# A change to a kernel

A Trainium2 kernel in raw Bass. Each change is traced through the code before it is run; then its result is given, and at the end why.

## The inputs

From the reference program:

~~~python
kernel_name = 'mk_decoder_preln_d4_seqx_r8_79ee2e'
~~~

The reference program's inputs, by name, type and shape:

~~~text
x: float32 [16, 128, 256]
ctx_1024: float32 [16, 128, 128]
fside_BxSx2_0: float32 [16, 128, 2]
mask_BxS2_bf1: bool [16, 128]
L0_attn_q_w: float32 [256, 256]
L0_attn_q_b: float32 [256]
L0_attn_k_w: float32 [256, 256]
L0_attn_k_b: float32 [256]
L0_attn_v_w: float32 [256, 256]
L0_attn_v_b: float32 [256]
L0_attn_o_w: float32 [256, 256]
L0_attn_o_b: float32 [256]
L0_xattn_Wq: float32 [256, 256]
L0_xattn_Wkv: float32 [128, 512]
L0_xattn_Wout: float32 [256, 256]
L0_xattn_bout: float32 [256]
L0_ffn_lut: float32 [16]
L0_ffn_gate_idx: int32 [688, 256]
L0_ffn_up_idx: int32 [688, 256]
L0_ffn_down_idx: int32 [256, 688]
L1_attn_Wq: float32 [256, 256]
L1_attn_bq: float32 [256]
L1_attn_Wk: float32 [256, 64]
L1_attn_bk: float32 [64]
L1_attn_Wv: float32 [256, 64]
L1_attn_bv: float32 [64]
L1_attn_Wo: float32 [64, 256]
L1_attn_bo: float32 [256]
L1_xattn_Wq: float32 [256, 2048]
L1_xattn_Wk: float32 [128, 1024]
L1_xattn_Wv: float32 [128, 1024]
L1_xattn_Wo: float32 [2048, 256]
L1_ffn_router_w: float32 [32, 256]
L1_ffn_e_bias: float32 [32]
L1_ffn_W_gate: float32 [32, 256, 128]
L1_ffn_W_up: float32 [32, 256, 128]
L1_ffn_W_down: float32 [32, 128, 256]
L1_ffn_shared_gate: float32 [256, 256]
L1_ffn_shared_up: float32 [256, 256]
L1_ffn_shared_down: float32 [256, 256]
L2_attn_Wq: float32 [256, 256]
L2_attn_bq: float32 [256]
L2_attn_Wk: float32 [64, 256]
L2_attn_bk: float32 [64]
L2_attn_Wv: float32 [64, 256]
L2_attn_bv: float32 [64]
L2_attn_Wo: float32 [256, 256]
L2_attn_bo: float32 [256]
L2_attn_q_gain: float32 [16]
L2_xattn_Wq: float32 [256, 256]
L2_xattn_bq: float32 [256]
L2_xattn_Wk: float32 [128, 256]
L2_xattn_bk: float32 [256]
L2_xattn_Wv: float32 [128, 256]
L2_xattn_bv: float32 [256]
L2_xattn_Wkv_dca: float32 [128, 512]
L2_xattn_bkv_dca: float32 [512]
L2_xattn_qn_w: float32 [16]
L2_xattn_qn_b: float32 [16]
L2_xattn_kn_w: float32 [16]
L2_xattn_kn_b: float32 [16]
L2_xattn_kn_dca_w: float32 [16]
L2_xattn_kn_dca_b: float32 [16]
L2_xattn_Wo: float32 [256, 256]
L2_xattn_bo: float32 [256]
L2_ffn_w_router: float32 [256, 8]
L2_ffn_w1: float32 [8, 256, 176]
L2_ffn_w2: float32 [8, 176, 256]
L2_ffn_w3: float32 [8, 256, 176]
L2_ffn_ws1: float32 [256, 352]
L2_ffn_ws2: float32 [352, 256]
L2_ffn_ws3: float32 [256, 352]
L3_attn_w_qkv: float32 [6144, 256]
L3_attn_w_out: float32 [256, 2048]
L3_xattn_Wq: float32 [256, 2048]
L3_xattn_Wk: float32 [128, 2048]
L3_xattn_Wv: float32 [128, 2048]
L3_xattn_Wo: float32 [2048, 256]
L3_xattn_gq: float32 [128]
L3_xattn_gk: float32 [128]
L3_ffn_router_weight: float32 [16, 256]
L3_ffn_e_bias: float32 [16]
L3_ffn_w_up: float32 [16, 256, 128]
L3_ffn_w_down: float32 [16, 128, 256]
L3_ffn_shared_up: float32 [256, 512]
L3_ffn_shared_down: float32 [512, 256]
~~~

## The kernel

This version passes the check below. Parts that the changes do not touch are left out, as marked.

~~~python
from contextlib import ExitStack
import numpy as np
import concourse.bass as bass
from concourse import mybir
ALU = mybir.AluOpType
ACT = mybir.ActivationFunctionType
AX = mybir.AxisListType
F32 = mybir.dt.float32
BF16 = mybir.dt.bfloat16
F16 = mybir.dt.float16
I32 = mybir.dt.int32
P = 128
NB = 16
D = 256
KD = D // P
DCTX = 128
GRP = 4
# ... lines 18 to 20 left out
FREQ = (1.0, 0.01)
# ... lines 22 to 27 stand in the diff
def held(eng, sem, value):
    if not isinstance(value, int) or value > SPARE:
        eng.wait_ge(sem, value)
def pick(ap, i):
    return ap[:, bass.ds(i, 1)]
class Layer:
    def __init__(self, nc, name):
        self.nc, self.name, self.stack, self.sems = nc, name, ExitStack(), []
    def __enter__(self):
        return self
    def sb(self, name, shape, dtype=F32):
        return self.stack.enter_context(self.nc.sbuf_tensor(f"{self.name}_{name}", shape, dtype))
    def sem(self, name):
        s = self.nc.alloc_semaphore(f"{self.name}_{name}")
        self.sems.append(s)
        return s
# ... lines 44 to 49 left out
class Core:
    def __init__(self, nc, ctx, consts):
        self.nc = nc
        sb = lambda n, s, d=F32: ctx.enter_context(nc.sbuf_tensor(n, s, d))
        self.x = sb("x_res", [P, NB, D])
        self.ident = sb("ident", [P, P])
# ... lines 56 to 63 stand in the diff
    arrived = nc.alloc_semaphore(f"{name}_weights_in")
    views, todo = [], []
    for source, rows, shape in parts:
        n = int(np.prod(shape))
        flat = arena[0:rows, at:at + n]
        names = " ".join(f"d{i}" for i in range(len(shape)))
        sizes = {f"d{i}": s for i, s in enumerate(shape)}
        views.append(flat.rearrange(f"p ({names}) -> p {names}", **sizes))
        todo.append((flat, source))
        at += n
    def fetch(sp):
# ... lines 75 to 81 stand in the diff
            @block.sync
            def _(sp):
                sp.dma_start(core.x[:, :, :], x_in.rearrange("b p d -> p b d")).then_inc(loaded, 16)
                sp.dma_start(core.ident[:, :], ident_in).then_inc(loaded, 16)
# ... lines 86 to 91 stand in the diff
                nc.vector.memset(core.minus_half[:, :], -0.5)
                nc.vector.memset(core.w_scale[:, :], W_SCALE)
def store_result(nc, core, out):
    with Layer(nc, "end") as L:
        stored = L.sem("stored")
        with nc.Block() as block:
            @block.sync
            def _(sp):
                sp.dma_start(out.rearrange("b p d -> p b d"), core.x[:, :, :]).then_inc(stored, 16)
                sp.wait_ge(stored, 16)
def top_first(nc, dve, v, k, n, iota, work, sel):
    eq, top = work["eq"], work["top"]
    rows = v.shape[1]
    wide = [P, rows, n]
    for r in range(k):
# ... lines 107 to 119 left out
        else:
# ... lines 121 to 127 stand in the diff
    experts = router["experts"] if router else 0
    placed = router["placed"] if router else None
    with Layer(nc, name) as L:
        sb, sem = L.sb, L.sem
        def room(n, shape, dtype=F32):
# ... lines 133 to 140 left out
        room.at = 0
# ... lines 142 to 147 left out
        xnT = [room(f"xnT{i}", [P, KD, NB * P], F16) for i in range(2)]
# ... lines 149 to 160 left out
        b_g, b_u, b_y = core.bank[0:2], core.bank[2:4], core.bank[4:8]
        var_ready, rstd_ready, xn_ready = sem("var_ready"), sem("rstd_ready"), sem("xn_ready")
        turned, xnT_ready, xg_ready = sem("turned"), sem("xnT_ready"), sem("xg_ready")
        xh_ready = sem("xh_ready")
        logits_made, logits_kept, scored = sem("logits_made"), sem("logits_kept"), sem("scored")
        combined, router_in = sem("combined"), sem("router_in")
        wi_loaded = [sem(f"wi_loaded{u}") for u in range(2)]
        wd_loaded = [sem(f"wd_loaded{u}") for u in range(2)]
        gu_made, act_done, h_made, hi_ready, h_ready, y_made, y_added, w_split = (sem(n) for n in (
            "gu_made", "act_done", "h_made", "hi_ready", "h_ready", "y_made", "y_added", "w_split"))
        picked, counted, hi_made = sem("picked"), sem("counted"), sem("hi_made")
        with nc.Block() as block:
            @block.sync
            def _(sp):
# ... lines 175 to 180 left out
                if router:
                    sp.dma_start(wr[:, :, :], router["w"].rearrange("(k p) e -> p k e", k=KD)
                                 ).then_inc(router_in, 16)
# ... lines 184 to 191 stand in the diff
                            sp.wait_ge(w_split, 2 * i + u - 1)
                            load(2 * i + u, u)
            @block.vector
            def _(dve):
# ... lines 196 to 242 left out
                def second_half(f, g):
                    dve.wait_ge(hi_ready, f + 1)
                    nc.vector.tensor_tensor(h16[g % 2][1][:, :], h[g % 2][:, :], h16[g % 2][0][:, :], ALU.subtract
                                            ).then_inc(h_ready, 1)
# ... lines 247 to 271 left out
            def _(pool):
                for g in range(NG):
                    at = slice(GRP * g, GRP * g + GRP)
                    pool.wait_ge(var_ready, g + 1)
                    nc.gpsimd.tensor_tensor(rstd[:, at], var[:, at], core.minus_half[:, 0:GRP], ALU.pow
                                            ).then_inc(rstd_ready, 1)
                def split(n, i, u):
                    if not (isinstance(n, int) and n < 2):
                        pool.wait_ge(y_made, nth(4 * (n - 2) + 3))
                    for loaded, w, (hi, lo) in ((wi_loaded, wi[u][:, :, :, :], [t[:, :, :, :] for t in wi16[u]]),
                                                (wd_loaded, wd[u][:, :], [t[:, :] for t in wd16[u]])):
                        pool.wait_ge(loaded[u], 16 * (i + 1))
                        up = core.w_scale[0:w.shape[0], :]
                        for _ in range(len(w.shape) - 2):
                            up = up.unsqueeze(1)
                        nc.gpsimd.tensor_tensor(w, w, up.to_broadcast(list(w.shape)), ALU.mult)
                        pool.drain()
                        nc.gpsimd.tensor_scalar(hi, w, 1.0, 1.0, ALU.mult, ALU.mult)
# ... lines 290 to 301 stand in the diff
                    act_.sem_inc(sm, SPARE)
                for g in range(NG):
# ... lines 304 to 315 left out
                    nc.scalar.copy(xnT[0][:, :, 512 * g:512 * g + 512], xg[g % 2][:, :, :]).then_inc(xh_ready, 1)
# ... lines 317 to 320 left out
                def activate(f, g):
                    act_.wait_ge(gu_made, nth(f))
                    nc.scalar.activation(s[g % 2][:, :], b_g[g % 2][0:width, :], ACT.Silu if gated else ACT.Relu,
                                         scale=1.0 / W_SCALE).then_inc(act_done, 1)
# ... lines 325 to 411 left out
    wide = [P, NB, experts]
# ... lines 413 to 487 left out
        at, step = 0, 1
# ... lines 489 to 513 left out
    def __init__(self, L, experts):
        self.places = L.sb("places", [P, NB, experts])
        self.weights = L.sb("weights", [P, NB, experts])
        self.x_hi = L.sb("x_hi", [P, NB, D], F16)
        self.x_lo = L.sb("x_lo", [P, NB, D], F16)
# ... lines 519 to 522 left out
        sb, sem = L.sb, L.sem
        two = lambda n, shape, t=F32: [sb(f"{n}{u}", shape, t) for u in range(2)]
# ... lines 525 to 539 left out
        b_x, b_h, b_y, b_out = core.bank[0:2], core.bank[2:4], core.bank[4:6], core.bank[6:8]
        tables_in, begun = sem("tables_in"), sem("begun")
# ... lines 542 to 564 left out
            def _(sp):
                sp.dma_start(place_iota[:, :], tables[0]).then_inc(tables_in, 16)
                sp.dma_start(token_iota[:, :], tables[1]).then_inc(tables_in, 16)
                for u in range(2):
                    sp.dma_start(facts[u][:, :, :].rearrange("p b i -> p (b i)"), tables[2]).then_inc(tables_in, 16)
                def load(e, u):
                    sp.dma_start(wi[u].rearrange("p a k w -> p (a k w)"),
                                 w_in[bass.ds(e, 1), :, :].rearrange("a p w -> (a p) w")
                                 ).then_inc(wi_loaded[u], 16)
                    sp.dma_start(wd[u], w_down[bass.ds(e, 1), :, :].rearrange("a p w -> (a p) w")
                                 ).then_inc(wd_loaded[u], 16)
                load(0, 0)
                load(1, 1)
                with sp.Fori(1, experts // 2) as i:
                    for u in range(2):
                        done(sp, y_made, 2 * i + u - 2)
                        load(2 * i + u, u)
            @block.tensor
            def _(pe):
                def fetch(e, u):
                    done(pe, sel_ready, e)
                    done(pe, xT_kept, e - 2)
                    for k in range(KD):
                        for b in range(NB):
                            for i, part in enumerate((placed.x_hi, placed.x_lo)):
                                nc.tensor.matmul(b_x[u][:, capacity * k:capacity * (k + 1)],
                                                 part[:, b, P * k:P * k + P], sel[u][:, b, :],
                                                 start=(b + i == 0), stop=(b == NB - 1 and i == 1))
                    at = KD * capacity
                    for b in range(NB):
                        last = nc.tensor.matmul(b_x[u][0:capacity, at:at + 3], sel[u][:, b, :],
                                                facts[u][:, b, :], start=(b == 0), stop=(b == NB - 1))
                    last.then_inc(fetched, 1)
# ... lines 598 to 729 left out
def behind(b, u, c, k, chunks):
    db, cc = divmod(c - k, chunks)
    if isinstance(b, int) and not 0 <= b + db < NB:
        return None
    return b + db, (u + db) % 2, cc, chunks * (b + db) + cc
def run_slots(eng, slot, chunks, peeled, extra):
# ... lines 736 to 741 left out
                slot(2 * i + u, u, c)
# ... lines 743 to 756 stand in the diff
        pe.sem_inc(self.turned, SPARE)
    def prime_act(self, act):
        act.sem_inc(self.kept, SPARE)
# ... lines 760 to 772 left out
    def normalise(self, dve, b):
        dve.wait_ge(self.rstd_ready, b + 1)
        dve.wait_ge(self.turned, nth(b - 1))
        self.nc.vector.tensor_scalar(self.xn[:, :], pick(self.core.x[:, :, :], b), self.mv[0][:, 0:1],
                                     self.rstd[:, 0:1], ALU.subtract, ALU.mult).then_inc(self.xn_ready, 1)
    def turn(self, pe, b):
        pe.wait_ge(self.xn_ready, b + 1)
        pe.wait_ge(self.kept, nth(b - 1))
        for k in range(KD):
            last = self.nc.tensor.transpose(self.bank[:, P * k:P * k + P], self.xn[:, P * k:P * k + P],
                                            self.core.ident[:, :])
        last.then_inc(self.turned, 1)
    def keep(self, act, b, u, users):
# ... lines 786 to 806 stand in the diff
        if prep != "direct":
            q_tok, k_tok = sb("q_tok", [P, 512]), sb("k_tok", [P, 512])
        if prep == "rope":
            qa, qb, ka, kb = (sb(n, [P, 512]) for n in ("qa", "qb", "ka", "kb"))
            cos, sin = sb("cos", [P, P]), sb("sin", [P, P])
        if prep == "rms":
            q_sq, k_sq = sb("q_sq", [P, 512]), sb("k_sq", [P, 512])
            ss, rr = sb("ss", [P, 2 * HC]), sb("rr", [P, 2 * HC])
            gains, gain = sb("gains", [P, 2]), sb("gain", [P, 1])
        if mask is not None:
            mrow_u8, mcol_u8 = sb("mrow_u8", [1, NB * P], mybir.dt.uint8), sb("mcol_u8", [P, NB], mybir.dt.uint8)
            mrow, mcol = sb("mrow", [1, NB * P], BF16), sb("mcol", [P, NB])
            one_row = sb("one_row", [1, P], BF16)
            mask_set = sem("mask_set")
            mrow_b = [sb(f"mrow_b{u}", [1, HC, P], BF16) for u in range(2)]
# ... lines 822 to 830 stand in the diff
             "q_made", "k_made", "v_made", "q_parts", "k_parts", "sq_ready", "ss_ready", "rr_ready",
             "k_ready", "q_turned", "turned", "qT_kept", "kT_kept", "v_kept", "s_made", "d_ready", "e_ready",
             "sum_ready", "p_ready", "p_turned", "pT_kept", "o_made", "oT_kept", "y_made", "y_added"))
        heads = lambda ap, n=HC: ap.rearrange("p (h w) -> p h w", h=n)
        wide = [P, HC, P]
        with nc.Block() as block:
            @block.sync
            def _(sp):
                if prep == "rope":
                    sp.dma_start(cos[:, :], tables[0]).then_inc(tables_in, 16)
                    sp.dma_start(sin[:, :], tables[1]).then_inc(tables_in, 16)
                elif prep == "rms":
                    sp.dma_start(gains[:, 0:1], tables[0].rearrange("(p o) -> p o", o=1)).then_inc(tables_in, 16)
                    sp.dma_start(gains[:, 1:2], tables[1].rearrange("(p o) -> p o", o=1)).then_inc(tables_in, 16)
                else:
                    sp.dma_start(mrow_u8[:, :], mask[0]).then_inc(tables_in, 16)
                    sp.dma_start(mcol_u8[:, :], mask[1]).then_inc(tables_in, 16)
                if ctxT is not None:
                    def load(b, u):
                        sp.dma_start(cT[u][:, :], ctxT[bass.ds(b, 1), :, :].rearrange("a p t -> (a p) t")
# ... lines 851 to 858 stand in the diff
                            sp.wait_ge(v_made, nth(NC * (2 * i + u - 2) + NC - 1))
                            load(2 * i + u, u)
            @block.tensor
            def _(pe):
# ... lines 863 to 869 stand in the diff
# ... lines 870 to 875 left out
                def project_out(it):
                    b, u, c, f = it
                    pe.wait_ge(oT_kept, nth(f))
# ... lines 879 to 887 stand in the diff
# ... lines 888 to 890 left out
                    if after_norm is not None:
                        pe.wait_ge(norm.kept, nth(after_norm))
# ... lines 893 to 903 left out
                def heads_out(it):
                    b, u, c, f = it
                    pe.wait_ge(pT_kept, nth(f))
                    pe.wait_ge(v_kept, nth(f))
                    pe.wait_ge(oT_kept, nth(f - 1))
                    for j in range(HC):
                        at = P * (j * KC // HC)
                        last = nc.tensor.matmul(b_o[:, P * j:P * j + P], v[c][:, at:at + P],
                                                pT[:, P * j:P * j + P], start=True, stop=True)
                    last.then_inc(o_made, 1)
                def scores(it):
# ... lines 915 to 923 left out
                    for j in range(HC):
                        at = P * (j * KC // HC)
                        last = nc.tensor.matmul(b_s[:, P * j:P * j + P], qT[c % 2][:, P * j:P * j + P],
                                                kT[c % 2][:, at:at + P], start=mask is None,
                                                stop=mask is None or j == HC - 1)
                    last.then_inc(s_made, 1)
# ... lines 930 to 938 stand in the diff
                        held(pe, k_ready, f)
# ... lines 940 to 956 stand in the diff
                    if prep == "direct":
                        pe.wait_ge(kT_kept, nth(f - 1))
                    else:
# ... lines 960 to 987 stand in the diff
                    if pr:
                        turn_probs(pr)
# ... lines 990 to 1000 left out
                    if c == 2 and behind(b, u, c, 0, NC):
                        if sc and prep != "direct":
                            pe.wait_ge(kT_kept, nth(sc[3]))
# ... lines 1004 to 1010 left out
            def _(dve):
                for s in (d_ready, oT_kept, y_added, ss_ready):
# ... lines 1013 to 1033 stand in the diff
                    nc.vector.tensor_reduce(smax[:, :], heads(b_s[:, :]), AX.X, ALU.max)
# ... lines 1035 to 1044 left out
                def rotate(made, bank, a, b_, parts, it):
                    b, u, c, f = it
                    dve.wait_ge(made, f + 1 if made is q_made else nth(f))
# ... lines 1048 to 1050 left out
                    half = [P, HC, P // 2]
# ... lines 1052 to 1103 left out
            def _(act):
# ... lines 1105 to 1107 left out
                act.wait_ge(tables_done, 1)
                def keep_probs(it):
                    b, u, c, f = it
# ... lines 1111 to 1116 stand in the diff
                    act.wait_ge(s_made, nth(f - 2))
                    bank = b_q if prep == "direct" else b_t
# ... lines 1119 to 1121 left out
                    else:
                        nc.scalar.copy(qT[c % 2][:, :], bank[:, :]).then_inc(qT_kept, 1)
                def keep_k(it, made):
# ... lines 1125 to 1127 left out
                    bank = b_k if prep == "direct" else b_t
                    nc.scalar.copy(kT[c % 2][:, :], bank[:, 0:KC * P]).then_inc(kT_kept, 1)
                def keep_v(it):
# ... lines 1131 to 1133 left out
                    if mask is not None:
                        if c == 0:
                            act.wait_ge(mask_set, b + 1)
# ... lines 1137 to 1143 stand in the diff
                    act.wait_ge(p_turned, nth(f - 2))
                    nc.scalar.activation(prob[c % 2][:, :], dif[c % 2][:, :], ACT.Exp, scale=scale
                                         ).then_inc(e_ready, 1)
                def square(it):
# ... lines 1148 to 1162 stand in the diff
                    if proj and prep == "direct":
                        keep_q(proj, q_made, proj[3] + 1)
                        keep_k(proj, k_made)
# ... lines 1166 to 1171 stand in the diff
                        keep_v(proj)
                run_slots(act, slot, NC, 1, K_O)
            @block.gpsimd
            def _(pool):
# ... lines 1176 to 1194 left out
                def slot(b, u, c):
# ... lines 1196 to 1201 stand in the diff
                        rsqrt(proj)
                    if sc:
                        divide(sc)
                run_slots(pool, slot, NC, 1, K_O)
def small_attention_layer(nc, core, name, weights, loaded, kind, scale, tables, ctxT=None):
    HC = 4
    HD = {"axial": 8}.get(kind, 16)
    H = {"axial": 32, "summed": 4}.get(kind, 16)
    NC = H // HC
    R = HC * HD
    NF = -(-H * HD // P)
    F = H * HD // NF
    causal = kind in ("summed", "grouped")
    split = kind == "split"
    W = (HD + 1) * (2 if split else 1)
    K_PROJ, K_S = NC, 2 * NC + (NC > 1)
    K_P, K_O = (K_S + 1, K_S + 1) if NC == 1 else (K_S + 2, K_S + 3)
    K_T, K_Y = K_O + 1, K_O + 2
# ... lines 1220 to 1222 left out
    wq, wkv, wo = weights["q"], weights.get("kv"), weights["o"]
    with Layer(nc, name) as L:
        sb, sem = L.sb, L.sem
        b_s, b_p, b_q, b_kv, b_t1, b_t2, b_o = (core.bank[0:2], core.bank[2], core.bank[3], core.bank[4],
                                                core.bank[5], core.bank[6], core.bank[7])
        norm = Norm(nc, core, L, b_q)
        qT = [sb(f"qT{u}", [P, NF, P]) for u in range(2)]
# ... lines 1230 to 1233 left out
        prob = [sb(f"prob{i}", [P, HC, P]) for i in range(2)]
# ... lines 1235 to 1239 left out
        oT = sb("oT", [P, NF, P])
# ... lines 1241 to 1254 left out
            whole, angles_ready = sb("whole", [P, NB, HD], I32), sem("angles_ready")
# ... lines 1256 to 1264 left out
        tables_in, tables_done, ctx_zeroed = sem("tables_in"), sem("tables_done"), sem("ctx_zeroed")
# ... lines 1266 to 1270 left out
        wide = [P, HC, P]
        MAIN = P - 16
        parts = ((0, MAIN), (MAIN, P)) if split else ((0, P),)
# ... lines 1274 to 1528 left out
                    nc.vector.tensor_tensor(a, x, consts["cos"][:, :].unsqueeze(1).to_broadcast([P, 20, HD]), ALU.mult)
# ... lines 1530 to 1539 left out
                    nc.vector.tensor_tensor(ss[:, :], rr[:, :], consts["gain"][:, :], ALU.mult)
# ... lines 1541 to 1719 left out
            def _(pool):
                def rsqrt(b):
                    pool.wait_ge(ss_ready, nth(b))
                    nc.gpsimd.tensor_tensor(rr[:, :], ss[:, :], core.minus_half[:, 0:n_rr], ALU.pow).then_inc(rr_ready, 1)
                def slot(b, u, c):
                    pj = behind(b, u, c, K_PROJ, NC)
                    if pj and c == 0 and kind in ("grouped", "split"):
                        rsqrt(pj[0])
                    if c == 0 and behind(b, u, c, 0, NC):
                        norm.rsqrt(pool, b)
                run_slots(pool, slot, NC, peeled, K_Y)
class LookUp:
    ENTRIES = 16
    def __init__(self, nc, core, L, indices, table, out):
        self.nc, self.cols = nc, indices.shape[1] // NB
        self.source, self.table_in, self.out = indices, table, out
        n = NB * self.cols
        shape = lambda ap: ap.rearrange("p (b w) -> p b w", b=NB)
        self.indices = shape(core.far[:, 0:n].bitcast(I32))
        self.values = shape(core.far[:, n:2 * n])
        self.table = L.sb("table", [P, self.ENTRIES])
        self.index = L.sb("index", [P, 1, self.cols], BF16)
        self.hits = [L.sb(f"hits{i}", [P, 1, self.cols], BF16) for i in range(6)]
        self.loaded, self.decoded, self.stored = L.sem("lut_loaded"), L.sem("lut_decoded"), L.sem("lut_stored")
# ... lines 1744 to 1765 left out
        slices = self.out.shape[0]
# ... lines 1767 to 1769 left out
def linear_attention_layer(nc, core, name, weights, loaded, tables, look_up):
    H, HD, EPS = 16, 16, 1e-6
    HF = P // HD
    KVW = P + HF
    wqk, wv, wo = weights
    K_PROJ, K_KV, K_OUT, K_Y = 1, 2, 3, 4
    peeled = 3
    with Layer(nc, name) as L:
        sb, sem = L.sb, L.sem
        b_qk, b_v, b_x, b_t, b_kv, b_o, b_ot, b_y = core.bank
        norm = Norm(nc, core, L, b_x)
# ... lines 1781 to 1784 left out
        qT = [sb(f"qT{u}", [P, KD, P]) for u in range(2)]
        kv = sb("kv", [P, KD, KVW])
        den, o_tok, oT, yb = sb("den", [P, KD, HF]), sb("o_tok", [P, D]), sb("oT", [P, KD, P]), sb("yb", [P, D])
        consts = {n: sb(f"t_{n}", [P, w]) for n, (w, _) in tables.items()}
        tables_in, tables_done = sem("tables_in"), sem("tables_done")
# ... lines 1790 to 1795 left out
            def _(sp):
                for n, (_, src) in tables.items():
                    sp.dma_start(consts[n][:, :], src).then_inc(tables_in, 16)
                decode.load(sp)
                decode.store(sp)
# ... lines 1801 to 1956 left out
            def _(pool):
                def slot(b, u, c):
                    if behind(b, u, c, 0, 1):
                        norm.rsqrt(pool, b)
                run_slots(pool, slot, 1, peeled, K_Y)
# ... lines 1962 to 2004 left out
    mask = i["mask_BxS2_bf1"].view(np.uint8)
# ... lines 2006 to 2054 left out
    return {k: np.ascontiguousarray(v) for k, v in a.items()}
# ... lines 2056 to 2070 stand in the diff
            (a["l0x_q"], P, (KD, D)), (a["l0x_kv"], P, (1, 512)), (a["l0x_o"], P, (KD, D))))
        l1a_w, l1a_in, l1a_fetch = claim(nc, core, core.near, 4096, "l1a", (
            (a["l1a_q"], P, (KD, 384)), (a["l1a_o"], 64, (1, D))))
        l2a_w, l2a_in, l2a_fetch = claim(nc, core, core.near, 5120, "l2a", (
            (a["l2a_q"], P, (KD, 384)), (a["l2a_o"], P, (KD, D))))
        l2x_w, l2x_in, l2x_fetch = claim(nc, core, core.near, 6400, "l2x", (
# ... lines 2077 to 2079 left out
        l0f_w = nc.dram_tensor("l0f_w", (8, P, 344 + D), F32).ap()
        small = {
# ... lines 2082 to 2098 left out
            "l2x": (dict(zip(("q", "kv", "o"), l2x_w)), l2x_in, "split", 0.25, {
# ... lines 2100 to 2102 left out
                "affine_w": ([P, 32], F32, [(main, bc("l2x_w1", P - 16)), (dca, bc("l2x_w2", 16))]),
# ... lines 2104 to 2135 stand in the diff
                    placed = Placed(between, 32)
                    ffn_layer(nc, core, name, a["l1f_in"][32:, :, :], a["l1f_down"][32:, :, :], 128, "silu",
# ... lines 2138 to 2140 left out
                                         (a["place_iota"], a["token_iota"], a["token_number"]))
# ... lines 2142 to 2152 stand in the diff
    import concourse.bacc as bacc
# ... lines 2154 to 2162 left out
~~~

## The check

Each version is built for the chip and then run in the instruction-level simulator with its race detector on. The run must end, and the outputs must be finite and agree with the reference within bounds. A version can fail by a data race, a semaphore race, a deadlock, NaN or inf, wrong values, a read of memory that it has not written, or a refusal by the build. The simulator fills memory that was never written with NaN and refuses most reads of bytes that still belong to an earlier tile.

## Change 1, to the kernel above

~~~diff
--- before.py
+++ after.py
@@ -22,6 +22,7 @@
 NEG = -1e30
 W_SCALE = 256.0
 HALVES = ((0, 0), (0, 1), (1, 0))
+PIECE = 1024
 SPARE = 2
 def nth(k):
     return k + 1 + SPARE
@@ -56,8 +57,8 @@
         self.ones = sb("ones", [P, P])
         self.minus_half = sb("minus_half", [P, 32])
         self.w_scale = sb("w_scale", [P, 1])
-        self.far = sb("far", [P, 16384])
-        self.near = sb("near", [P, 12288])
+        self.far = sb("far", [P, 17 * PIECE])
+        self.near = sb("near", [P, 13 * PIECE])
         self.arrived = {}
         self.bank = [ctx.enter_context(nc.psum_tensor(f"bank{i}", [P, 512], F32)) for i in range(8)]
 def claim(nc, core, arena, at, name, parts):
@@ -75,7 +76,36 @@
         for flat, source in todo:
             sp.dma_start(flat, source).then_inc(arrived, 16)
     return views, (arrived, 16 * len(parts)), fetch
-def load_constants(nc, core, x_in, ident_in, prefetch=()):
+class SplitWeights:
+    def __init__(self, nc, arena, name, parts):
+        self.nc, self.arena = nc, arena
+        self.arrived = nc.alloc_semaphore(f"{name}_weights_in")
+        self.todo, self.weights, at = [], [], 0
+        for source, shape in parts:
+            n = shape[0] * shape[1]
+            self.todo.append((arena[:, PIECE + at:PIECE + at + n], source))
+            self.weights.append(lambda k, c, w, half, at=at, width=shape[1]: self.halves(at + width * k + c, w, half))
+            at += n
+        self.pieces = at // PIECE
+    def fetch(self, sp):
+        for place, source in self.todo:
+            sp.dma_start(place, source).then_inc(self.arrived, 16)
+    def halves(self, at, w, half):
+        k, c = divmod(at, PIECE)
+        piece = self.arena[:, PIECE * k:PIECE * k + PIECE].bitcast(F16)
+        return piece[:, PIECE * half + c:PIECE * half + c + w]
+    def split(self, pool, k):
+        if k == 0:
+            pool.wait_ge(self.arrived, 16 * len(self.todo))
+        w = self.arena[:, PIECE * (k + 1):PIECE * (k + 2)]
+        hi, lo = (self.halves(PIECE * k, PIECE, i) for i in range(2))
+        self.nc.gpsimd.tensor_scalar(w, w, W_SCALE, 1.0, ALU.mult, ALU.mult)
+        pool.drain()
+        self.nc.gpsimd.tensor_scalar(hi, w, 1.0, 1.0, ALU.mult, ALU.mult)
+        pool.drain()
+        self.nc.gpsimd.tensor_tensor(lo, w, hi, ALU.subtract)
+        pool.drain()
+def load_constants(nc, core, x_in, ident_in, prefetch=(), to_split=()):
     with Layer(nc, "begin") as L:
         loaded = L.sem("loaded")
         with nc.Block() as block:
@@ -86,6 +116,11 @@
                 for fetch in prefetch:
                     fetch(sp)
                 sp.wait_ge(loaded, 32)
+            @block.gpsimd
+            def _(pool):
+                for weights in to_split:
+                    for k in range(weights.pieces):
+                        weights.split(pool, k)
             @block.vector
             def _(dve):
                 nc.vector.memset(core.ones[:, :], 1.0)
@@ -121,7 +156,7 @@
             nc.vector.tensor_tensor(sel, sel, eq, ALU.add)
         nc.vector.scalar_tensor_tensor(v, eq, NEG, v, ALU.mult, ALU.add)
     dve.drain()
-def ffn_layer(nc, core, name, w_in, w_down, width, act, router=None, per=1, prefetch=()):
+def ffn_layer(nc, core, name, w_in, w_down, width, act, router=None, per=1, split_ahead=()):
     gated = act == "silu"
     slices = w_in.shape[0]
     halves = 2 if gated else 1
@@ -184,8 +219,8 @@
                     router["load"](sp, L, router_in)
                 load(0, 0)
                 load(1, 1)
-                for fetch in prefetch:
-                    fetch(sp)
+                for ahead in split_ahead:
+                    ahead.fetch(sp)
                 if slices > 2:
                     with sp.Fori(1, slices // 2) as i:
                         for u in range(2):
@@ -290,12 +325,12 @@
                         pool.drain()
                         nc.gpsimd.tensor_tensor(lo, w, hi, ALU.subtract)
                     pool.drain().then_inc(w_split, 1)
-                for n in range(2):
-                    split(n, 0, n)
-                if slices > 2:
-                    with pool.Fori(1, slices // 2) as i:
-                        for u in range(2):
-                            split(2 * i + u, i, u)
+                pieces = [(ahead, k) for ahead in split_ahead for k in range(ahead.pieces)]
+                per_slice = -(-len(pieces) // (slices - 2)) if pieces else 0
+                for n in range(slices):
+                    split(n, n // 2, n % 2)
+                    for ahead, k in pieces[per_slice * max(n - 2, 0):per_slice * max(n - 1, 0)]:
+                        ahead.split(pool, k)
             @block.scalar
             def _(act_):
                 for sm in (act_done,) + (() if gated else (h_made,)):
@@ -743,14 +778,19 @@
     for f in range(NB * chunks, NB * chunks + extra):
         slot(f // chunks, (f // chunks) % 2, f % chunks)
 class Norm:
-    def __init__(self, nc, core, L, bank):
-        self.nc, self.core, self.bank = nc, core, bank
+    def __init__(self, nc, core, L, bank, halves=False):
+        self.nc, self.core, self.bank, self.halves = nc, core, bank, halves
         self.stats = L.sb("ln_stats", [P, 6])
         self.mv = [L.sb(f"ln_mv{u}", [P, 2]) for u in range(2)]
         self.var = L.sb("ln_var", [P, 1])
         self.rstd = L.sb("ln_rstd", [P, 1])
         self.xn = L.sb("ln_xn", [P, D])
-        self.xnT = [L.sb(f"ln_xnT{u}", [P, KD, P]) for u in range(2)]
+        if halves:
+            self.whole = L.sb("ln_whole", [P, KD, P])
+            self.xnT = [[L.sb(f"ln_xnT{u}{i}", [P, KD, P], F16) for i in range(2)] for u in range(2)]
+            self.hi_kept, self.split = L.sem("xnT_hi_kept"), L.sem("xnT_split")
+        else:
+            self.xnT = [L.sb(f"ln_xnT{u}", [P, KD, P]) for u in range(2)]
         self.var_ready, self.rstd_ready = L.sem("ln_var_ready"), L.sem("ln_rstd_ready")
         self.xn_ready, self.turned, self.kept = L.sem("xn_ready"), L.sem("xn_turned"), L.sem("xnT_kept")
     def prime_pe(self, pe):
@@ -786,21 +826,35 @@
         act.wait_ge(self.turned, nth(b))
         for sem, value in users:
             act.wait_ge(sem, value)
-        self.nc.scalar.copy(self.xnT[u][:, :, :].rearrange("p k t -> p (k t)"), self.bank[:, 0:D]
-                            ).then_inc(self.kept, 1)
-def wide_attention_layer(nc, core, name, wq, wk, wv, wo, loaded, kv_heads, prep, scale, ctxT=None,
-                         tables=None, mask=None, prefetch=()):
+        if self.halves:
+            if not (isinstance(b, int) and b < 1):
+                act.wait_ge(self.split, b)
+            self.nc.scalar.copy(self.whole[:, :, :].rearrange("p k t -> p (k t)"), self.bank[:, 0:D]
+                                ).then_inc(self.kept, 1)
+            act.drain()
+            self.nc.scalar.copy(self.xnT[u][0][:, :, :], self.whole[:, :, :]).then_inc(self.hi_kept, 1)
+        else:
+            self.nc.scalar.copy(self.xnT[u][:, :, :].rearrange("p k t -> p (k t)"), self.bank[:, 0:D]
+                                ).then_inc(self.kept, 1)
+    def second_half(self, pool, b, u):
+        pool.wait_ge(self.hi_kept, b + 1)
+        self.nc.gpsimd.tensor_tensor(self.xnT[u][1][:, :, :], self.whole[:, :, :], self.xnT[u][0][:, :, :],
+                                     ALU.subtract).then_inc(self.split, 1)
+def wide_attention_layer(nc, core, name, weights, kv_heads, prep, scale, ctxT=None,
+                         tables=None, mask=None):
     HC = 4
     NC = 4
     KC = kv_heads // NC
     K_PROJ, K_S, K_P, K_O = NC, NC + 1, NC + 3, NC + 4
+    wq, wk, wv, wo = weights
     with Layer(nc, name) as L:
         sb, sem = L.sb, L.sem
         b_q, b_k, b_v, b_s, b_p, b_o, b_y, b_t = core.bank
-        norm = Norm(nc, core, L, b_t)
+        norm = Norm(nc, core, L, b_t, halves=True)
         two = lambda n, w=512: [sb(f"{n}{i}", [P, w]) for i in range(2)]
         v = [sb(f"v{c}", [P, KC * P]) for c in range(NC)]
-        qT, kT, dif, prob, oT = two("qT"), two("kT", KC * P), two("dif"), two("prob"), two("oT")
+        qT, kT, dif, prob = two("qT"), two("kT", KC * P), two("dif"), two("prob")
+        oT = [[sb(f"oT{u}{i}", [P, 512], F16) for i in range(2)] for u in range(2)]
         pT = sb("pT", [P, 512])
         smax, ssum = sb("smax", [P, HC]), sb("ssum", [P, HC])
         srec = two("srec", HC)
@@ -822,9 +876,12 @@
             mcol_b = [sb(f"mcol_b{u}", [P, 1]) for u in range(2)]
         if ctxT is not None:
             cT = two("cT", P)
+            cT16 = [[sb(f"cT16{u}{i}", [P, P], F16) for i in range(2)] for u in range(2)]
+            ctx_hi, ctx_split = sem("ctx_hi"), sem("ctx_split")
             ctx_in = [sem(f"ctx_in{u}") for u in range(2)]
-        tables_in, tables_done = sem("tables_in"), sem("tables_done")
-        n_tables = 0
+        tables_in, tables_done, o_hi = sem("tables_in"), sem("tables_done"), sem("o_hi")
+        if prep == "direct":
+            scale = scale / W_SCALE ** 2
         (q_made, k_made, v_made, q_parts, k_parts, sq_ready, ss_ready, rr_ready, k_ready, q_turned, turned,
          qT_kept, kT_kept, v_kept, s_made, d_ready, e_ready, sum_ready, p_ready, p_turned, pT_kept,
          o_made, oT_kept, y_made, y_added) = (sem(n) for n in (
@@ -851,8 +908,6 @@
                                      ).then_inc(ctx_in[u], 16)
                     load(0, 0)
                     load(1, 1)
-                for fetch in prefetch:
-                    fetch(sp)
                 if ctxT is not None:
                     with sp.Fori(1, NB // 2) as i:
                         for u in range(2):
@@ -863,7 +918,6 @@
                 norm.prime_pe(pe)
                 for s in (v_made, k_made, turned, s_made, p_turned, o_made):
                     pe.sem_inc(s, SPARE)
-                pe.wait_ge(loaded[0], loaded[1])
                 pe.wait_ge(tables_done, 1)
                 def turn_probs(it):
                     b, u, c, f = it
@@ -879,9 +933,10 @@
                     if c == 0:
                         pe.wait_ge(y_added, nth(b - 1))
                     for j in range(HC):
-                        last = nc.tensor.matmul(b_y[:, 0:D], oT[c % 2][:, P * j:P * j + P],
-                                                wo[:, HC * c + j, :], start=(c == 0 and j == 0),
-                                                stop=(c == NC - 1 and j == HC - 1))
+                        for p, q in HALVES:
+                            last = nc.tensor.matmul(b_y[:, 0:D], oT[c % 2][q][:, P * j:P * j + P],
+                                                    wo(HC * c + j, 0, D, p), start=(c + j + p + q == 0),
+                                                    stop=(c == NC - 1 and j == HC - 1 and p == 1))
                     if c == NC - 1:
                         last.then_inc(y_made, 1)
                 def turn_q(it, after_norm):
@@ -930,9 +985,9 @@
                 def project_q(it):
                     b, u, c, f = it
                     if c == 0:
-                        pe.wait_ge(norm.kept, nth(b))
+                        pe.wait_ge(norm.split, b + 1)
                         if ctxT is not None:
-                            pe.wait_ge(ctx_in[u], ctx_turn(b))
+                            pe.wait_ge(ctx_split, b + 1)
                     if prep == "direct":
                         pe.wait_ge(qT_kept, nth(f - 1))
                     else:
@@ -940,17 +995,24 @@
                     if prep == "direct":
                         for j in range(HC):
                             for k in range(KD):
-                                last = nc.tensor.matmul(b_q[:, P * j:P * j + P],
-                                                        wq[:, k, 512 * c + P * j:512 * c + P * j + P],
-                                                        norm.xnT[u][:, k, :], start=(k == 0), stop=(k == KD - 1))
+                                for p, q in HALVES:
+                                    last = nc.tensor.matmul(b_q[:, P * j:P * j + P],
+                                                            wq(k, 512 * c + P * j, P, p), norm.xnT[u][q][:, k, :],
+                                                            start=(k + p + q == 0), stop=(k == KD - 1 and p == 1))
                     else:
-                        for k in range(KD):
-                            last = nc.tensor.matmul(b_q[:, :], norm.xnT[u][:, k, :],
-                                                    wq[:, k, 512 * c:512 * c + 512],
-                                                    start=(k == 0), stop=(k == KD - 1))
+                        last = by_tokens(b_q, u, wq, 512 * c, 512)
                     last.then_inc(q_made, 1)
-                def ctx_turn(b):
-                    return 16 * (b // 2 + 1)
+                def by_tokens(bank, u, w, at, width):
+                    for k in range(KD):
+                        for p, q in HALVES:
+                            last = nc.tensor.matmul(bank[:, 0:width], norm.xnT[u][q][:, k, :], w(k, at, width, p),
+                                                    start=(k + p + q == 0), stop=(k == KD - 1 and p == 1))
+                    return last
+                def by_context(bank, u, w, at, width):
+                    for p, q in HALVES:
+                        last = nc.tensor.matmul(bank[:, 0:width], cT16[u][q][:, :], w(0, at, width, p),
+                                                start=(p + q == 0), stop=(p == 1))
+                    return last
                 def project_k(it):
                     b, u, c, f = it
                     w = KC * P
@@ -960,28 +1022,22 @@
                         held(pe, k_ready, f)
                     if prep == "direct":
                         for j in range(KC):
-                            last = nc.tensor.matmul(b_k[:, P * j:P * j + P],
-                                                    wk[:, 0, w * c + P * j:w * c + P * j + P], cT[u][:, :],
-                                                    start=True, stop=True)
+                            for p, q in HALVES:
+                                last = nc.tensor.matmul(b_k[:, P * j:P * j + P], wk(0, w * c + P * j, P, p),
+                                                        cT16[u][q][:, :], start=(p + q == 0), stop=(p == 1))
                     elif ctxT is not None:
-                        last = nc.tensor.matmul(b_k[:, 0:w], cT[u][:, :], wk[:, 0, w * c:w * c + w],
-                                                start=True, stop=True)
+                        last = by_context(b_k, u, wk, w * c, w)
                     else:
-                        for k in range(KD):
-                            last = nc.tensor.matmul(b_k[:, 0:w], norm.xnT[u][:, k, :],
-                                                    wk[:, k, w * c:w * c + w], start=(k == 0), stop=(k == KD - 1))
+                        last = by_tokens(b_k, u, wk, w * c, w)
                     last.then_inc(k_made, 1)
                 def project_v(it):
                     b, u, c, f = it
                     w = KC * P
                     pe.wait_ge(v_kept, nth(f - 1))
                     if ctxT is not None:
-                        last = nc.tensor.matmul(b_v[:, 0:w], cT[u][:, :], wv[:, 0, w * c:w * c + w],
-                                                start=True, stop=True)
+                        last = by_context(b_v, u, wv, w * c, w)
                     else:
-                        for k in range(KD):
-                            last = nc.tensor.matmul(b_v[:, 0:w], norm.xnT[u][:, k, :],
-                                                    wv[:, k, w * c:w * c + w], start=(k == 0), stop=(k == KD - 1))
+                        last = by_tokens(b_v, u, wv, w * c, w)
                     last.then_inc(v_made, 1)
                 def slot(b, u, c):
                     proj, sc, pr, ou = (behind(b, u, c, k, NC) for k in (K_PROJ, K_S, K_P, K_O))
@@ -1013,21 +1069,27 @@
                     dve.sem_inc(s, SPARE)
                 dve.wait_ge(tables_in, 32)
                 if prep == "rms":
-                    nc.vector.tensor_tensor(gain[:, :], gains[:, 0:1], gains[:, 1:2], ALU.mult)
+                    nc.vector.scalar_tensor_tensor(gain[:, :], gains[:, 0:1], W_SCALE ** -2, gains[:, 1:2],
+                                                   ALU.mult, ALU.mult)
+                if prep == "rope":
+                    for table in (cos, sin):
+                        nc.vector.tensor_scalar(table[:, :], table[:, :], 1.0 / W_SCALE, None, ALU.mult)
                 if mask is not None:
                     nc.vector.memset(one_row[:, :], 1.0)
                     nc.vector.tensor_scalar(mrow[:, :], mrow_u8[:, :], -1.0, -NEG, ALU.add, ALU.mult)
-                    nc.vector.tensor_copy(mcol[:, :], mcol_u8[:, :])
+                    nc.vector.tensor_scalar(mcol[:, :], mcol_u8[:, :], 1.0 / W_SCALE, None, ALU.mult)
                 dve.drain().then_inc(tables_done, 1)
                 def residual(it):
                     b, u, c, f = it
                     dve.wait_ge(y_made, b + 1)
                     xb = pick(core.x[:, :, :], b).rearrange("p a d -> p (a d)")
-                    nc.vector.tensor_tensor(xb, b_y[:, 0:D], xb, ALU.add).then_inc(y_added, 1)
+                    nc.vector.scalar_tensor_tensor(xb, b_y[:, 0:D], 1.0 / W_SCALE, xb, ALU.mult, ALU.add
+                                                   ).then_inc(y_added, 1)
                 def keep_o(it):
                     b, u, c, f = it
-                    dve.wait_ge(o_made, nth(f))
-                    nc.vector.tensor_copy(oT[c % 2][:, :], b_o[:, :]).then_inc(oT_kept, 1)
+                    dve.wait_ge(o_hi, f + 1)
+                    nc.vector.tensor_tensor(oT[c % 2][1][:, :], b_o[:, :], oT[c % 2][0][:, :], ALU.subtract
+                                            ).then_inc(oT_kept, 1)
                 def less_max(it):
                     b, u, c, f = it
                     dve.wait_ge(s_made, nth(f))
@@ -1111,6 +1173,10 @@
                     act.wait_ge(p_turned, nth(f))
                     act.wait_ge(o_made, nth(f - 1))
                     nc.scalar.copy(pT[:, :], b_p[:, :]).then_inc(pT_kept, 1)
+                def keep_o(it):
+                    b, u, c, f = it
+                    act.wait_ge(o_made, nth(f))
+                    nc.scalar.copy(oT[c % 2][0][:, :], b_o[:, :]).then_inc(o_hi, 1)
                 def keep_q(it, made, value):
                     b, u, c, f = it
                     act.wait_ge(made, value)
@@ -1137,7 +1203,8 @@
                         nc.scalar.activation(v[c][:, :], b_v[:, 0:KC * P], ACT.Copy,
                                              scale=mcol_b[u][:, 0:1]).then_inc(v_kept, 1)
                     else:
-                        nc.scalar.copy(v[c][:, :], b_v[:, 0:KC * P]).then_inc(v_kept, 1)
+                        nc.scalar.activation(v[c][:, :], b_v[:, 0:KC * P], ACT.Copy, scale=1.0 / W_SCALE
+                                             ).then_inc(v_kept, 1)
                 def exponentials(it):
                     b, u, c, f = it
                     act.wait_ge(d_ready, nth(f))
@@ -1148,15 +1215,18 @@
                     b, u, c, f = it
                     act.wait_ge(q_made, f + 1)
                     act.wait_ge(ss_ready, nth(f - 1))
-                    nc.scalar.activation(q_sq[:, :], b_q[:, :], ACT.Square).then_inc(sq_ready, 1)
+                    nc.scalar.activation(q_sq[:, :], b_q[:, :], ACT.Square, scale=1.0 / W_SCALE).then_inc(sq_ready, 1)
                     act.wait_ge(k_made, nth(f))
-                    nc.scalar.activation(k_sq[:, :], b_k[:, :], ACT.Square).then_inc(sq_ready, 1)
+                    nc.scalar.activation(k_sq[:, :], b_k[:, :], ACT.Square, scale=1.0 / W_SCALE).then_inc(sq_ready, 1)
                 def slot(b, u, c):
                     proj, sc, pr, ou = (behind(b, u, c, k, NC) for k in (K_PROJ, K_S, K_P, K_O))
                     if pr:
                         keep_probs(pr)
                     if sc and prep != "direct":
                         keep_q(sc, q_turned, sc[3] + 1)
+                    if pr:
+                        keep_o(pr)
+                    if sc and prep != "direct":
                         keep_k(sc, turned)
                     if proj and prep == "rms":
                         square(proj)
@@ -1166,6 +1236,9 @@
                     if c == 2 and behind(b, u, c, 0, NC):
                         norm.keep(act, b, u, ((v_made, nth(NC * (b - 2) + NC - 1)),)
                                   if not (isinstance(b, int) and b < 2) else ())
+                        if ctxT is not None:
+                            act.wait_ge(ctx_in[u], 16 * (b // 2 + 1))
+                            nc.scalar.copy(cT16[u][0][:, :], cT[u][:, :]).then_inc(ctx_hi, 1)
                     if sc:
                         exponentials(sc)
                     if proj:
@@ -1196,6 +1269,12 @@
                     proj, sc, pr, ou = (behind(b, u, c, k, NC) for k in (K_PROJ, K_S, K_P, K_O))
                     if c == 0 and behind(b, u, c, 0, NC):
                         norm.rsqrt(pool, b)
+                    if c == 3 and behind(b, u, c, 0, NC):
+                        norm.second_half(pool, b, u)
+                        if ctxT is not None:
+                            pool.wait_ge(ctx_hi, b + 1)
+                            nc.gpsimd.tensor_tensor(cT16[u][1][:, :], cT[u][:, :], cT16[u][0][:, :], ALU.subtract
+                                                    ).then_inc(ctx_split, 1)
                     if proj and prep == "rope":
                         add_parts(proj)
                     if proj and prep == "rms":
@@ -2056,15 +2135,12 @@
 def program(nc, a, out, layers):
     with ExitStack() as ctx:
         core = Core(nc, ctx, a)
-        l1x_w, l1x_in, l1x_fetch = claim(nc, core, core.far, 0, "l1x", (
-            (a["l1x_q"], P, (KD, 2048)), (a["l1x_k"], P, (1, 1024)), (a["l1x_v"], P, (1, 1024)),
-            (a["l1x_o"], P, (16, D))))
-        l3a_w, l3a_in, l3a_fetch = claim(nc, core, core.far, 0, "l3a", (
-            (a["l3a_q"], P, (KD, 2048)), (a["l3a_k"], P, (KD, 2048)), (a["l3a_v"], P, (KD, 2048)),
-            (a["l3a_o"], P, (16, D))))
-        l3x_w, l3x_in, l3x_fetch = claim(nc, core, core.near, 0, "l3x", (
-            (a["l3x_q"], P, (KD, 2048)), (a["l3x_k"], P, (1, 2048)), (a["l3x_v"], P, (1, 2048)),
-            (a["l3x_o"], P, (16, D))))
+        l1x_w = SplitWeights(nc, core.far, "l1x", (
+            (a["l1x_q"], (KD, 2048)), (a["l1x_k"], (1, 1024)), (a["l1x_v"], (1, 1024)), (a["l1x_o"], (16, D))))
+        l3a_w = SplitWeights(nc, core.far, "l3a", (
+            (a["l3a_q"], (KD, 2048)), (a["l3a_k"], (KD, 2048)), (a["l3a_v"], (KD, 2048)), (a["l3a_o"], (16, D))))
+        l3x_w = SplitWeights(nc, core.near, "l3x", (
+            (a["l3x_q"], (KD, 2048)), (a["l3x_k"], (1, 2048)), (a["l3x_v"], (1, 2048)), (a["l3x_o"], (16, D))))
         l0a_w, l0a_in, l0a_fetch = claim(nc, core, core.near, 0, "l0a", (
             (a["l0a_qk"], P, (KD, 512)), (a["l0a_v"], P, (KD, D)), (a["l0a_o"], P, (KD, D))))
         l0x_w, l0x_in, l0x_fetch = claim(nc, core, core.near, 2560, "l0x", (
@@ -2104,32 +2180,30 @@
                 "affine_b": ([P, 32], F32, [(main, bc("l2x_b1", P - 16)), (dca, bc("l2x_b2", 16))]),
                 "out_bias": ([P, D], F32, [(every, bc("l2x_bo"))])}, a["ctxT"]),
         }
-        fetches = {"begin": [l0a_fetch, l0x_fetch, l1a_fetch, l2a_fetch, l2x_fetch], "l0f": [l1x_fetch],
-                   "l2f": [l3a_fetch, l3x_fetch]}
-        first = layers[0]
-        if first != LAYERS[0]:
-            fetches = {"begin": [f for n, f in (("l0a", l0a_fetch), ("l0x", l0x_fetch), ("l1a", l1a_fetch), ("l2a", l2a_fetch), ("l2x", l2x_fetch),
-                                                 ("l1x", l1x_fetch), ("l3a", l3a_fetch), ("l3x", l3x_fetch))
-                                 if n in layers]}
-        get = lambda n: fetches.get(n, ())
-        load_constants(nc, core, a["x"], a["ident"], get("begin"))
+        small_fetches = {"l0a": l0a_fetch, "l0x": l0x_fetch, "l1a": l1a_fetch, "l2a": l2a_fetch, "l2x": l2x_fetch}
+        wide = {"l1x": l1x_w, "l3a": l3a_w, "l3x": l3x_w}
+        ahead = {"l0f": [l1x_w], "l2f": [l3a_w, l3x_w]} if layers == LAYERS else {}
+        begin = [] if ahead else [wide[n] for n in layers if n in wide]
+        load_constants(nc, core, a["x"], a["ident"],
+                       [small_fetches[n] for n in layers if n in small_fetches] + [w.fetch for w in begin], begin)
+        get = lambda n: ahead.get(n, ())
         for name in layers:
             if name == "l0a":
                 linear_attention_layer(nc, core, name, l0a_w, l0a_in, {
                     "qk_bias": (512, bc("l0a_bqk")), "v_bias": (D, bc("l0a_bv")), "out_bias": (D, bc("l0a_bo")),
                     "own_head": (136, a["own_head"])}, (a["l0f_idx"], a["l0f_lut"], l0f_w))
             if name == "l0f":
-                ffn_layer(nc, core, name, l0f_w[:, :, 0:344], l0f_w[:, 0:86, 344:], 86, "silu", prefetch=get(name))
+                ffn_layer(nc, core, name, l0f_w[:, :, 0:344], l0f_w[:, 0:86, 344:], 86, "silu", split_ahead=get(name))
             if name in small:
                 small_attention_layer(nc, core, name, *small[name])
             elif name == "l1x":
-                wide_attention_layer(nc, core, name, *l1x_w, l1x_in, 8, "direct", 128 ** -0.5, a["ctxT"],
+                wide_attention_layer(nc, core, name, l1x_w.weights, 8, "direct", 128 ** -0.5, a["ctxT"],
                                      mask=(a["mask_row"], a["mask_col"]))
             elif name == "l3a":
-                wide_attention_layer(nc, core, name, *l3a_w, l3a_in, 16, "rope", 128 ** -0.5,
+                wide_attention_layer(nc, core, name, l3a_w.weights, 16, "rope", 128 ** -0.5,
                                      tables=(a["l3a_cos"], a["l3a_sin"]))
             elif name == "l3x":
-                wide_attention_layer(nc, core, name, *l3x_w, l3x_in, 16, "rms", 128 ** -0.5, a["ctxT"],
+                wide_attention_layer(nc, core, name, l3x_w.weights, 16, "rms", 128 ** -0.5, a["ctxT"],
                                      tables=(a["l3x_gq"], a["l3x_gk"]))
             elif name == "l1f":
                 with Layer(nc, "l1p") as between:
@@ -2142,11 +2216,11 @@
             elif name == "l2f":
                 ffn_layer(nc, core, name, a["l2f_in"], a["l2f_down"], 88, "silu",
                           make_router(nc, core, a["l2f_router"], None, (a["falling8"],),
-                                      8, 0, 0, 2, 1.0, 0.0, per=2), per=2, prefetch=get(name))
+                                      8, 0, 0, 2, 1.0, 0.0, per=2), per=2, split_ahead=get(name))
             elif name == "l3f":
                 ffn_layer(nc, core, name, a["l3f_in"], a["l3f_down"], 128, "relu2",
                           make_router(nc, core, a["l3f_router"], a["l3f_bias"], (a["falling16"], a["falling4"]),
-                                      16, 4, 2, 2, 1.0, 1e-20), prefetch=get(name))
+                                      16, 4, 2, 2, 1.0, 1e-20), split_ahead=get(name))
         store_result(nc, core, out)
 LAYERS = ["l0a", "l0x", "l0f", "l1a", "l1x", "l1f", "l2a", "l2x", "l2f", "l3a", "l3x", "l3f"]
 def kernel(**inputs):
~~~

### Trace

1. Hunks in order.
   - `PIECE = 1024`; `far` 16384 to 17408 words, `near` 12288 to 13312.
   - New class `SplitWeights`: DMA into arena from word 1024, fp16 halves one piece lower; semaphore `{name}_weights_in`.
   - `load_constants`: a gpsimd body splitting `to_split`.
   - `ffn_layer`: `split_ahead`; the pool's `Fori` becomes a Python loop with pieces interleaved.
   - `Norm`: `whole`, fp16 `xnT[u][0/1]`, semaphores `hi_kept`, `split`.
   - Wide attention: `oT`, `cT16` as fp16 pairs; `ctx_hi`, `ctx_split`, `o_hi`; the `loaded` wait removed.
   - PE: three matmuls per product over `HALVES`; banks `b_q`, `b_k`, `b_v`, `b_y`.
   - DVE/ACT: factors of 1/256 in tables, gain, mask column, residual, v, squares; ACT `keep_o`.
   - Pool: second halves at c == 3.
   - `program`: new weight objects, `ahead`, `begin`.

2. Space. Growth is 2 × 4096 B = 8192 B per partition. Arenas are now 69632 + 53248 = 122880 B; `x` is 16384; ident, ones, minus_half and w_scale add 1156; sum 140420 B. In l3a: v 8192, qT/kT/dif/prob 16384, oT 4096, pT 2048, tokens 4096, rope parts 8192, cos/sin 1024, norm about 4.2 KB: roughly 48 KB more, near 189 KB against about 208 KiB. The FFN total cannot be formed, because its allocations are left out.

3. Arena bounds. l1x holds 4096+1024+1024+4096 = 10240 words, 10 pieces, ending at 11264. l3a holds 16384, ending at 17408, exactly `far`. l3x holds 12288, ending at 13312, exactly `near`. All are multiples of 1024, so `at // PIECE` drops nothing.

4. Does the in-place split destroy unsplit weights? `split(k)` reads words 1024(k+1).. and writes halves in 1024k..1024(k+1). For k=0 that is the free piece; for k=1 it overwrites raw piece 0, already consumed; last k=15 writes piece 15 and reads piece 16. A `pool.drain()` separates scale, hi, lo and the next piece. Each elementwise operation stays on the same partitions, so the Trainium skill's warning about Q7 cores reading another core's partitions does not bite. Safe.

5. Can a weight view cross a piece? q: offset 2048k+512c(+128j), width 128 or 512. l1x k starts at 4096, offset 256c+128j; v starts at 5120, offset 256c, width 256; o starts at 6144, offset 256(4c+j), width 256. For l3a/l3x, 512-wide views start at multiples of 512. None crosses 1024. The lambda binds `at=at` before `at += n`.

6. l0f has 8 slices: `per_slice = ceil(10/6) = 2`; n=0,1 take none, n=2 takes 0:2, n=6 takes 8:10, n=7 an empty 10:12. l2f: 28 pieces; with 20 slices per_slice is 2, n=15 takes 26:28. With no pieces the conditional avoids the division. Slice waits keep their values: n=2 gives i=1, u=0, `16 * (i + 1)` = 32, as the Fori gave.

7. Does the pool hang on `arrived`? SP issues `load(0,0)`, `load(1,1)`, then `ahead.fetch(sp)` before its Fori. The first `ahead.split` comes after slice 2's split, whose load waits for w_split ≥ 1, given by n=0. Four DMAs give 64 = `16 * len(self.todo)`. No cycle. PE in the later layer lost its `loaded` wait; the pool's wait and final drain precede the block end, and the same boundary carries `core.ones` from DVE to later layers.

8. Old contents of the arenas. `far` is used by `LookUp` in l0a, before l0f; `near` under l3x held l0a to l2x weights, all used before l2f. Whether `room` takes arena words is in omitted lines; it remains open, but l3a and l3x already filled both arenas in l2f.

9. Norm handshakes. ACT for b: waits `turned`, `v_made` of block b-2 (last chunk), and `split` ≥ b for b ≥ 1. b=0: none; b=1: split ≥ 1, from pool's b=0; b=15: ≥ 15. That protects `whole`. `act.drain()` then orders the write of `whole` before its read. `kept` fires on the only copy that reads the bank, so `b_t` may be reused. The pool waits `hi_kept` ≥ b+1 and increments `split`; PE waits `norm.split, b + 1`, which covers both halves. Reuse of `xnT[u][1]` follows ACT's v_made wait through hi_kept; PE matmuls complete in order by the Trainium skill's TensorE page.

10. Slots for these. ACT keep is at slot 4b+2, pool at 4b+3, `project_q` at 4b+4 (K_PROJ=4). ACT's split wait at 4b+2 needs pool slot 4b-1. No cycle. In the tail `behind(b,u,c,0,NC)` is None, so b=16 adds nothing.

11. Context. ACT waits `ctx_in[u]` for 16(b//2+1): 16 for b=0,1, 128 for b=14,15. SP reloads `cT[u]` only after v_made of b-2, which PE made after ctx_split of b-2, after both readers ended. `cT16[u]` reuse is behind `norm.keep`'s v_made wait just above. Closed.

12. oT. ACT copies `b_o` after o_made nth(f); DVE waits `o_hi` ≥ f+1, then subtracts, so the two readers of one bank do not overlap. PE's next `heads_out` waits oT_kept nth(f-1). Could ACT overwrite `oT[c%2][0]` while PE reads f-2? heads_out(f) is in PE slot f+7 (K_P), project_out(f-2) in slot f+6 (K_O=8), and matmuls finish in order. Closed.

13. Can the new ACT wait deadlock? ACT does keep_probs(pr), keep_q(sc), keep_o(pr), keep_k(sc). `heads_out(pr)` waits pT_kept of f (given first), old v_kept and oT_kept f-1. A cycle arises if PE runs scores(sc), needing kT_kept, before heads_out(pr). PE's calls there are left out. Placing `keep_o` between keep_q and keep_k fits heads_out between the two turns. Unresolved, with nothing printed showing the cycle.

14. Scales. Direct: q and k each carry 256, scores 65536, `scale / W_SCALE ** 2` cancels; the -1e30 mask still gives exp = 0. Rope: cos and sin carry 1/256. Rms: squares use 1/256 and the gain product carries 256^-2; its application is left out, but one combined gain matches the factor for q times k. v gets 1/256 directly or through mcol; the output gets it in `residual`. fp16 lo terms stay in range.

15. Matmul flags. `start=(k+p+q==0)` is true once per group; stop falls on (1,0) of the last k, the last of `HALVES`. project_out: start only at c=j=p=q=0, stop at c=3, j=3, p=1. Groups sharing `b_q` run one after another in disjoint columns, so cleared bits do no harm. Operands are fp16 on both sides, PSUM fp32. Pool instructions touch SBUF only; DVE's subtraction has one PSUM input.

16. Program. `layers == LAYERS` gives ahead for l0f and l2f and an empty `begin`; the added gpsimd body is then empty. Small fetches remain at the beginning.

17. No fault follows from the printed lines. The riskiest new access is the ACT read of `b_o` with the write of `oT[c % 2][0]`, closed by `act.wait_ge(o_made, nth(f))` and DVE's `dve.wait_ge(o_hi, f + 1)`. The remaining risks are PE's unseen slot order (a hang) and FFN space. The forecast is a pass.

Verdict before the run: it passes the check (chance of passing: 79 in 100).

### Result

The version passed the check.

## Why change 1 passed

A near version was refused by the build:

~~~text
ValueError: I-4303: Engine Pool is invalid for TensorScalarPtr instruction. Must be DVE. A scalar_tensor_tensor runs only on the Vector engine (DVE), and the compiler refuses the program. Use nc.vector.scalar_tensor_tensor
  line 2194, in program: ffn_layer(nc, core, name, l0f_w[:, :, 0:344], l0f_w[:, 0:86, 344:], 86, "silu", split_ahead=get(name))
  line 304, in ffn_layer: @block.gpsimd
  line 331, in _: ahead.split(pool, k)
  line 104, in split: self.nc.gpsimd.scalar_tensor_tensor(lo, w, W_SCALE, hi, ALU.mult, ALU.subtract)
~~~

From that version to this one:

~~~diff
--- before.py
+++ after.py
@@ -100,7 +100,9 @@
         w = self.arena[:, PIECE * (k + 1):PIECE * (k + 2)]
         hi, lo = (self.halves(PIECE * k, PIECE, i) for i in range(2))
-        self.nc.gpsimd.tensor_scalar(hi, w, W_SCALE, 1.0, ALU.mult, ALU.mult)
+        self.nc.gpsimd.tensor_scalar(w, w, W_SCALE, 1.0, ALU.mult, ALU.mult)
         pool.drain()
-        self.nc.gpsimd.scalar_tensor_tensor(lo, w, W_SCALE, hi, ALU.mult, ALU.subtract)
+        self.nc.gpsimd.tensor_scalar(hi, w, 1.0, 1.0, ALU.mult, ALU.mult)
+        pool.drain()
+        self.nc.gpsimd.tensor_tensor(lo, w, hi, ALU.subtract)
         pool.drain()
 def load_constants(nc, core, x_in, ident_in, prefetch=(), to_split=()):
~~~

The easiest place to break was `SplitWeights.split`, new code that must form scaled high and low fp16 halves on the Pool engine. This version uses three instructions there: `tensor_scalar(w, w, W_SCALE, 1.0, ...)`, `tensor_scalar(hi, w, 1.0, 1.0, ...)` and `tensor_tensor(lo, w, hi, ALU.subtract)`, with `pool.drain()` after each.

The near version left `w` unscaled and folded the factor into `nc.gpsimd.scalar_tensor_tensor(lo, w, W_SCALE, hi, ALU.mult, ALU.subtract)`. The build named that line and refused it with "Must be DVE". The rule comes from that message: `scalar_tensor_tensor` runs only on the Vector engine. Scaling `w` in place first lets a plain subtract make `lo`.

The added write of `w` is harmless. It stays inside the raw piece at 1024(k+1), which the next call overwrites with its halves only after the last drain. All operands are in SBUF. The change's other `scalar_tensor_tensor` calls, in `residual` and for `gain`, are on `nc.vector`, so the same rule allows them.

The trace in hindsight. The forecast was right. Steps 3 to 6 decide the data side: 10, 16 and 12 pieces fit, and none is lost or overwritten raw. Step 15 tested Pool only for memory ("Pool instructions touch SBUF only") and never asked whether each opcode is allowed on Pool, which is what the near version failed. Steps 2, 8 and 13 rested partly on left-out lines: the FFN space, what `room` takes, and PE's slot order. The pass settles that the space fits and that PE's order does not hang in the simulator, and that no overlap in the arenas spoiled a checked run. Behaviour on the chip is not run.

To carry over. When a change adds Pool arithmetic, check each opcode against its engine as well as the operands' memory: the build refuses a `scalar_tensor_tensor` on Pool, while an in-place `tensor_scalar` and a `tensor_tensor` with drains between them pass.
